# A change to a kernel

A Trainium2 kernel in raw Bass. Each change is traced through the code before it is run; then its result is given, and at the end why.

## The inputs

From the reference program:

~~~python
kernel_name = 'mk_flamingo_gated_d1_seqx_r2_4460f4'
~~~

The reference program's inputs, by name, type and shape:

~~~text
x: float32 [4, 1024, 512]
ctx_1024: float32 [4, 1024, 512]
g_xattn: float32 [1]
g_ffn: float32 [1]
L0_ffn_w_gate: float32 [1536, 512]
L0_ffn_w_up: float32 [1536, 512]
L0_ffn_w_down: float32 [512, 1536]
~~~

## The kernel

This version passes the check below. Parts that the changes do not touch are left out, as marked.

~~~python
from contextlib import ExitStack
import concourse.bass as bass
import numpy as np
from concourse import mybir
ALU = mybir.AluOpType
ACT = mybir.ActivationFunctionType
AX = mybir.AxisListType
F32 = mybir.dt.float32
F16 = mybir.dt.float16
I16 = mybir.dt.int16
U16 = mybir.dt.uint16
B, T, H, NH, HD, I = 4, 1024, 512, 16, 32, 1536
N = B * T
NT = N // 128
OT = I // 128
CC = H // 128
NCH = N // 512
MAGIC = 12582912.0
QMAX = 32767.0
SCALE = float(np.float32(1.0) / np.sqrt(np.float32(HD)))
QPOW, KPOW = 2.0 ** -5, 2.0 ** -6
NQ = B * NH // 4
NHALF = 2 * NQ
LEAD = 3
NXL, NWL, NWQ, NP = 7, 4, 2, 5
# ... lines 26 to 32 stand in the diff
        jobs.setdefault(n - 8, []).append(("load", n))
        jobs.setdefault(n - 4, []).append(("stat", n))
        if n % 8 == 7:
            jobs.setdefault(n - 2, []).append(("deviation", n // 8))
    return jobs
def gate_weight_jobs():
    jobs = {}
    def put(g, *job):
        jobs.setdefault(g, []).append(job)
    for k in range(OT):
        put(32 + 4 * k, "wload", 0, k)
        put(38 + 4 * k, "wmax", 0, k)
    put(83, "wscale", 0)
    put(85, "wscale_r", 0)
    put(87, "wall", 0)
    put(89, "wnorm_1", 0)
    put(91, "wnorm_2", 0)
    put(93, "wnorm_3", 0)
    for k in range(OT):
        put(90 + 8 * k, "wload", 0, 12 + k)
        put(100 + 8 * k, "wdivide", 0, k)
        put(106 + 8 * k, "wround", 0, k)
        put(108 + 8 * k, "wrounded", 0, k)
        put(110 + 8 * k, "wscaled", 0, k)
        put(115 + 8 * k, "wturn", 0, k)
        put(118 + 8 * k, "wstore", 0, k)
# ... lines 59 to 78 left out
class Step:
    def __init__(self, g):
# ... lines 81 to 98 left out
        if 0 <= p and p + 2 < NQ and w in (0, 2, 6, 8, 10, 14):
            k = (0, 2, 6, 8, 10, 14).index(w)
# ... lines 101 to 123 left out
        self.sum = (hf, s // 2) if last and s % 2 == 1 else (hf, {1: 0, 4: 2, 7: 1}[s]) if inside and s % 3 == 1 else None
# ... lines 125 to 147 left out
def all_steps():
# ... lines 149 to 152 left out
    for i, st in enumerate(steps):
# ... lines 154 to 161 left out
    cp, ot = u // OT, u % OT
# ... lines 163 to 171 left out
BESIDE_NO = {job: n for n, job in enumerate(BESIDE)}
def unit_uses():
    uses = [("turn", 0, 1), ("turn", 0, 0)]
    for st in STEPS:
        if st.maxima:
            uses += [("max", st.hm, 2 * st.im), ("max", st.hm, 2 * st.im + 1)]
        if st.out is not None:
            uses.append(("out", st.out))
        if st.turn is not None:
            uses.append(("turn", *st.turn))
        uses += [j for j in st.side if j[0] == "wturn"]
    return uses
UNIT_USES = unit_uses()
UNIT = {use: n for n, use in enumerate(UNIT_USES)}
def turn_no(p, w, half):
    return 4 * p + 2 * (w if p else 1 - w) + half + 1
def score_no(hf, kt, h):
    return 32 * hf + 4 * kt + h + 1
def max_no(hm, u):
    return 16 * hm + u + 1
def den_no(hf, n):
    return 3 * hf + n + 1
def sum_no(hf, n):
    return 3 * hf + (1, 3, 2)[n]
def rope_no(p, w):
    return 1 if p == 0 else 2 * p + w
def w_no(m, k):
    return 12 * m + k + 1
# ... lines 200 to 206 stand in the diff
        self.nc, self.at, self.end = nc, (nc.sbuf_base + 63) // 64 * 64, nc.sbuf_usable_end // 64 * 64
    def __call__(self, name, shape, dt):
        size = int(np.prod(shape[1:])) * {F32: 4, F16: 2, I16: 2, U16: 2}[dt]
        t = self.nc.alloc_sbuf_tensor_at(name, shape, dt, offset=self.at)
        self.at += (size + 63) // 64 * 64
        assert self.at <= self.end, (name, self.at, self.end)
        return t
class Kernel:
    def __init__(self, nc, ctx, x, ctx_in, gx, gf, wg, wu, wd, cos_d, sin_d, id_d, bias_d, out):
        self.nc = nc
        self.gx, self.gf, self.w_in = gx, gf, (wg, wu, wd)
        self.cos_d, self.sin_d, self.id_d, self.bias_d = cos_d, sin_d, id_d, bias_d
        self.xr = x.rearrange("b (i p) c -> b p i c", p=128)
        self.cr = ctx_in.rearrange("b (i p) c -> b p i c", p=128)
        self.x_rows = x.rearrange("b t c -> (b t) c")
        self.out_rows = out.rearrange("b t c -> (b t) c")
        self.x2_d = nc.dram_tensor("x2_scratch", (N, H), F32).ap()
        self.x2r = self.x2_d.rearrange("(b i p) c -> b p i c", b=B, p=128)
        self.bias_s = nc.dram_tensor("bias_scratch", (4 * NH, T), F16).ap()
        self.part_d = [[nc.dram_tensor(f"part{i}{j}_scratch", shape, F16).ap() for j, shape in enumerate(((2, 2, 128, 512), (2, 1, 128, T)))]
                       for i in range(2)]
        self.gate_d = nc.dram_tensor("gate_scratch", (OT, 128, N), F32).ap()
        self.up_d = nc.dram_tensor("up_scratch", (OT, 128, N), F32).ap()
        self.wt_d = [[nc.dram_tensor(f"wt{m}{j}_scratch", (128, OT, H), F16).ap() for j in range(2)] for m in range(3)]
        self.quad = quad = [ctx.enter_context(nc.psum_tensor(f"quad{i}", [128, 1024], F32)) for i in range(4)]
        self.score = [quad[2][:, 0:512], quad[2][:, 512:1024]]
        self.num, self.den = quad[3][:, 0:512], quad[3][:, 512:1024]
        A = Arena(nc)
        self.ident = A("ident", [128, 128], F32)
        self.gg = A("gg", [128, 2], F32)
        self.tg = A("tg", [128, 2], F32)
        self.half = A("half", [128, 8], F32)
        self.mv1 = A("mv1", [128, NT, 2], F32)
        self.mv2 = A("mv2", [128, NT, 2], F32)
        self.rs1 = A("rs1", [128, NT], F32)
        self.nm1 = A("nm1", [128, NT], F32)
        self.rs2 = A("rs2", [128, NT], F32)
# ... lines 244 to 256 stand in the diff
        self.ones = A("ones", [128, HD], F32)
        self.eps = A("eps", [128, 8], F32)
        self.one_half = A("one_half", [128, 8], F32)
        self.minus = A("minus", [128, 8], F32)
        self.seventh = A("seventh", [128, 1], F32)
        self.reach = A("reach", [128, NT, 2], F32)
        self.xg = [A(f"xg{i}", [128, 8, 128], F32) for i in range(4)]
        self.cg = [A(f"cg{i}", [128, 8, 128], F32) for i in range(3)]
        self.QA = [A(f"QA{i}", [128, 2, 4, 512], F16) for i in range(2)]
        self.KA = [A(f"KA{i}", [128, 4, T], F16) for i in range(2)]
        self.Pb = [A(f"P{i}", [128, 4, 512], F32) for i in range(NP)]
        at = A.at - 2 * 8192
        self.bias = nc.alloc_sbuf_tensor_at("bias", [32, T], F32, offset=at)
        self.biash = [nc.alloc_sbuf_tensor_at(f"biash{i}", [32, T], F16, offset=at + 4096 + 2048 * i) for i in range(2)]
        self.Ps = [A(f"Ps{i}", [128, 4, 512], F32) for i in range(3)]
        self.numT = A("numT", [128, 512], F32)
        self.denT = A("denT", [128, 512], F32)
        self.rdn = A("rdn", [128, 4, 4], F32)
        x2s_at = A.at
        self.x2s = A("x2s", [128, 8, 128], F32)
        self.cm = [A(f"cm{i}", [128, 32], F16) for i in range(2)]
        self.crow = [A(f"crow{i}", [32, 128], F16) for i in range(2)]
        self.st1 = [A(f"st1{i}", [128, 6], F32) for i in range(2)]
        self.st2 = A("st2", [128, 8, 4, 6], F32)
        self.rmx = A("rmx", [128, 8, 4], F32)
# ... lines 282 to 287 left out
        self.xl = [A(f"xl{i}", [128, H], F32) for i in range(NXL)]
        A.at = x_and_w
        self.wl = [A(f"wl{i}", [128, 512], F32) for i in range(3)]
        self.wq = [A(f"wq{i}", [128, 512], F32) for i in range(NWQ)]
        self.wh = [[A(f"wh{i}{j}", [128, 512], F16) for j in range(2)] for i in range(2)]
        self.wi = A("wi", [128, 512], I16)
        early = A.at
        self.xn = A("xn", [128, 8, 128], F32)
        self.t1 = [A(f"t1{i}", [128, 8, 128], F32) for i in range(2)]
        self.t2 = A("t2", [128, 8, 128], F32)
        self.hi = [A(f"hi{i}", [128, T], F16) for i in range(2)]
        self.lo = [A(f"lo{i}", [128, T], F16) for i in range(2)]
        gq_at = A.end - 2 * OT * N
        self.gq = nc.alloc_sbuf_tensor_at("gq", [128, OT, N], I16, offset=gq_at)
        A.at = early
        self.Wg = [A(f"Wg{i}", [128, OT, H], F16) for i in range(2)]
        self.xf = [A(f"xf{i}", [128, H], F32) for i in range(NXF)]
        A.at = start
        self.x_hi = A("x_hi", [128, CC, N], F16)
        self.x_lo = A("x_lo", [128, CC, N], F16)
        self.ev = [A(f"ev{i}", [128, GW], F32) for i in range(NEV)]
        after_x = A.at
        assert after_x <= gq_at <= early
        self.Wu = [[A(f"Wu{i}{j}", [128, 1, H], F16) for j in range(2)] for i in range(2)]
        gt_at = A.at
# ... lines 313 to 319 stand in the diff
        assert A.at <= gq_at
        A.at = start
        self.uf = [A(f"uf{i}", [128, GW], F32) for i in range(NUF)]
        self.uq = [A(f"uq{i}", [128, GW], I16) for i in range(NUQ)]
        self.oh = [A(f"oh{i}", [128, OT, 512], F16) for i in range(2)]
        self.ol = [A(f"ol{i}", [128, OT, 512], F16) for i in range(2)]
        self.oq = [A(f"oq{i}", [128, 512], I16) for i in range(2)]
        self.xr2 = [A(f"xr2{i}", [128, H], F32) for i in range(NXR)]
        assert A.at <= gt_at
# ... lines 329 to 335 stand in the diff
        self.d_cg = [sem(f"d_cg{i}") for i in range(3)]
        self.d_xg = [sem(f"d_xg{i}") for i in range(4)]
        self.d_xl = [sem(f"d_xl{i}") for i in range(NXL)]
        self.d_part = [sem(f"d_part{i}") for i in range(2)]
        self.d_st = [sem(f"d_st{i}") for i in range(2)]
        self.d_crow = [sem(f"d_crow{i}") for i in range(2)]
        self.d_x2s = sem("d_x2s")
        self.d_acc = [sem(f"d_acc{i}") for i in range(2)]
        self.d_wl = [sem(f"d_wl{i}") for i in range(NWL)]
        self.d_wh = [[sem(f"d_wh{i}{j}") for j in range(2)] for i in range(2)]
        self.d_Wg, self.d_Wd = sem("d_Wg"), sem("d_Wd")
        self.d_Wu = [sem(f"d_Wu{i}") for i in range(2)]
        self.d_xf = [sem(f"d_xf{i}") for i in range(NXF)]
        self.d_ev = [sem(f"d_ev{i}") for i in range(NEV)]
        self.d_gt = [sem(f"d_gt{i}") for i in range(NGT)]
        self.d_uf = [sem(f"d_uf{i}") for i in range(NUF)]
        self.d_xr = [sem(f"d_xr{i}") for i in range(NXR)]
        self.d_out = [sem(f"d_out{i}") for i in range(NXR)]
        self.pe_turn, self.pe_max = sem("pe_turn"), sem("pe_max")
        self.pe_score, self.pe_pv, self.pe_den = sem("pe_score"), sem("pe_pv"), sem("pe_den")
        self.pe_tden, self.pe_tnum, self.pe_wturn = sem("pe_tden"), sem("pe_tnum"), sem("pe_wturn")
        self.pe_tx, self.pe_prj, self.pe_down = sem("pe_tx"), sem("pe_prj"), sem("pe_down")
        self.a_tg, self.a_bias = sem("a_tg"), sem("a_bias")
        self.a_xn, self.a_hi, self.a_exp = sem("a_xn"), sem("a_hi"), sem("a_exp")
# ... lines 360 to 366 stand in the diff
        self.v_rec, self.v_x2, self.v_x2b = sem("v_rec"), sem("v_x2"), sem("v_x2b")
# ... lines 368 to 374 stand in the diff
        self.g_ropek = sem("g_ropek")
        self.g_sum, self.g_x2, self.g_r1, self.g_r2 = sem("g_sum"), sem("g_x2"), sem("g_r1"), sem("g_r2")
        self.g_wq = sem("g_wq")
        self.g_wsc, self.g_wdiv = sem("g_wsc"), sem("g_wdiv")
    def bank(self, use, half):
        return self.quad[UNIT[use] % 2][:, 512 * half:512 * half + 512]
    def bank_release(self, use, half):
        n = UNIT[use] - 2
        while n >= 0:
            kind, *a = UNIT_USES[n]
            if kind == "max":
                return self.v_max, max_no(*a)
            if kind == "out":
                return (self.v_x2 if half else self.v_rec), a[0] + 1
            if kind == "turn":
                return self.v_lo, turn_no(*a, half)
            if half == 0:
                return self.v_wl, w_no(*a)
            n -= 2
        return None
    def beside_bank(self, job):
        z = BESIDE_NO[job] % 2
        return self.quad[3][:, 512 * z:512 * z + 512]
    def beside_release(self, job):
        n = BESIDE_NO[job] - 2
        if n < 0:
            return None
        return (self.v_xlo, BESIDE[n][1] + 1) if BESIDE[n][0] == "x" else (self.v_wl, w_no(*BESIDE[n][1:]))
    def w_buffer(self, m, k):
        if m == 0:
            return k % 3, k // 3, (0, k - 3) if k >= 3 else None
        n = 24 * (m - 1) + k
        old = ((n - 4) // 24 + 1, (n - 4) % 24) if n >= 4 else (0, 21 + n) if n < 3 else None
        return n % 4, n // 4 + (8 if n % 4 < 3 else 0), old
    def w_tile(self, m, k):
        if m < 2:
            return self.w_in[m][128 * k:128 * k + 128, :]
        return self.w_in[2][128 * (k // 3):128 * (k // 3) + 128, 512 * (k % 3):512 * (k % 3) + 512]
    def scalar(self, k):
        return self.qs[:, k:k + 1]
def columns(p):
    return p // 4, slice(128 * (p % 4), 128 * (p % 4) + 128)
QS = {n: k for k, n in enumerate(
# ... lines 418 to 424 stand in the diff
Q_NO = {n: k + 1 for k, n in enumerate(Q_OPS)}
# ... lines 426 to 445 stand in the diff
        b, c = columns(p)
        if p >= 3:
            e.wait_ge(K.pe_pv, 16 * (p - 3) + 16)
        e.dma_start(K.cg[p % 3][:, :, :], K.cr[b, :, :, c]).then_inc(K.d_cg[p % 3], 16)
    def load_x_columns(p):
        b, c = columns(p)
        if p >= 4:
            e.wait_ge(K.g_x2, 2 * (p - 4) + 2)
        e.dma_start(K.xg[p % 4][:, :, :], K.xr[b, :, :, c]).then_inc(K.d_xg[p % 4], 16)
    def load_rows(n):
        if n >= NXL:
            e.wait_ge(K.v_st1, n - NXL + 1)
        e.dma_start(K.xl[n % NXL][:, :], K.x_rows[128 * n:128 * n + 128, :]).then_inc(K.d_xl[n % NXL], 16)
    def store_parts(p, w):
        e.wait_ge(K.a_hi, turn_no(p, w, 1))
        if p >= 2:
            e.wait_ge(K.d_st[p % 2], 112 * (p // 2))
        dst = [K.part_d[p % 2][w][n].rearrange("c r t -> r c t") for n in range(2)]
        n = (2, 1)[w]
        e.dma_start(dst[0], K.hi[w][:, :].rearrange("r (c t) -> r c t", c=n)).then_inc(K.d_part[w], 16)
        e.wait_ge(K.v_lo, turn_no(p, w, 1))
        e.dma_start(dst[1], K.lo[w][:, :].rearrange("r (c t) -> r c t", c=n)).then_inc(K.d_part[w], 16)
    def load_stack(p, w):
        if p >= 2:
            e.wait_ge(K.pe_score, score_no(2 * (p - 2) + 1, 7, 3))
# ... lines 471 to 473 left out
        for n, part in enumerate(((0, 0, 1), (0, 1, 0))[w]):
# ... lines 475 to 487 left out
        row = K.QA[p % 2][100:101, qc, :, :].rearrange("o h (n q) -> o (h n) q", q=128)
# ... lines 489 to 580 left out
    def store_projection(n, dst_d):
        ot, cp = n
        k = (12 * cp + ot) if dst_d is K.gate_d else 48 + 4 * ot + cp
        e.wait_ge(K.a_ev, k + 1)
        e.dma_start(dst_d[ot, :, 1024 * cp:1024 * cp + 1024], K.ev[k % NEV][:, :]).then_inc(K.d_ev[k % NEV], 16)
    def load_wu(ot):
        if ot == 0:
            e.wait_ge(K.pe_prj, 36)
# ... lines 589 to 592 left out
        if ot >= 2:
            e.wait_ge(K.pe_prj, 48 + 4 * (ot - 2) + 4)
# ... lines 595 to 598 left out
    for cp in range(4):
        for ot in range(OT):
# ... lines 601 to 610 left out
    def load_gate(n):
        cp, ot = n % 4, n // 4
        k = 12 * cp + ot
        e.wait_ge(K.d_ev[k % NEV], 16 * (k // NEV + 1))
        if n >= NGT:
            e.wait_ge(K.a_gq, n - NGT + 1)
        e.dma_start(K.gt[n % NGT][:, :], K.gate_d[ot, :, GW * cp:GW * cp + GW]).then_inc(K.d_gt[n % NGT], 16)
    load_gate(0)
    load_gate(1)
    for ot in range(OT):
        if ot + 1 < OT:
            load_wu(ot + 1)
        for cp in range(4):
# ... lines 624 to 634 left out
    def load_up(ot, sl, w):
        n = uf_uses[0]
        uf_uses[0] += 1
        if n >= NUF:
            if n - NUF < 48:
                e.wait_ge(K.a_uabs, n - NUF + 1)
# ... lines 641 to 643 left out
    def load_product(n):
        load_up(n // 4, slice(GW * (n % 4), GW * (n % 4) + GW), GW)
    def load_o(n):
        ch, ot = TODO[n]
# ... lines 648 to 652 left out
    for k in range(NEV):
        e.wait_ge(K.d_ev[k], 16 * 32)
    e.wait_ge(K.pe_prj, 96)
    for n in range(NUF - 1):
        load_product(n)
    for n in range(48):
        if n + NUF - 1 < 48:
            load_product(n + NUF - 1)
        if n == 26:
            e.wait_ge(K.v_g2, 48)
# ... lines 663 to 683 left out
def tensor_program(e, K):
# ... lines 685 to 728 left out
    before = None
# ... lines 730 to 781 left out
        before = st
# ... lines 783 to 793 left out
    def project(k, W, wslot, cp, nq, between):
        z = k % nq
        for h in range(2):
# ... lines 797 to 805 left out
            for n, (w_, x_, c) in enumerate(terms):
                mm = e.matmul(K.quad[z][:, 512 * h:512 * h + 512], w_[:, wslot, 128 * c:128 * c + 128], x_[:, c, c0:c0 + 512],
                              start=n == 0, stop=n == 11)
        mm.then_inc(K.pe_prj, 1)
# ... lines 810 to 812 left out
    for cp in range(4):
        for ot in range(OT):
# ... lines 815 to 822 left out
    for ot in range(OT):
        e.wait_ge(K.d_Wu[ot % 2], 32 * (ot // 2) + 32)
        for cp in range(4):
            project(48 + 4 * ot + cp, K.Wu[ot % 2], 0, cp, 4, ())
    for ch in range(NCH):
        k = ch % 2
        for i in range(4):
# ... lines 830 to 839 left out
            for ot in range(OT):
                if i == 0:
                    e.wait_ge(K.v_ol, OT * ch + ot + 1)
                for o, r in ((K.oh, 0), (K.ol, 0), (K.oh, 1)):
# ... lines 844 to 846 left out
def scalar_program(e, K):
    def normalize(p, first, last):
        b = p // 4
        for i in range(first, last):
# ... lines 851 to 858 left out
            e.activation(K.xn[:, i, :], K.xg[p % 4][:, i, :], ACT.Identity, scale=K.rs1[:, n:n + 1], bias=K.nm1[:, n:n + 1]).then_inc(K.a_xn, 1)
    def turned(p, w, half):
# ... lines 861 to 863 left out
        e.activation(K.hi[w][:, 512 * half:512 * half + 512], K.bank(("turn", p, w), half), ACT.Copy, scale=(QPOW, KPOW)[w]).then_inc(K.a_hi, 1)
    def exponent(hf, kt, h):
# ... lines 866 to 878 left out
        e.activation(K.Pb[pb][:, h, :], K.score[h % 2], ACT.Exp, scale=SCALE / (QPOW * KPOW)).then_inc(K.a_exp, 1)
    def high_weight(m, n, ps):
# ... lines 881 to 883 left out
        e.activation(K.wh[n % 2][0][:, :], ps, ACT.Copy).then_inc(K.a_wh, 1)
# ... lines 885 to 887 left out
    e.activation(K.biash[0][:, :], K.bias[:, :], ACT.Copy).then_inc(K.a_bias, 1)
# ... lines 889 to 892 left out
    for st in STEPS:
# ... lines 894 to 896 left out
        if st.num_out is not None:
# ... lines 898 to 903 left out
            e.activation(K.numT[:, :], K.num, ACT.Copy, scale=K.tg[:, 0:1]).then_inc(K.a_num, 1)
        if st.den_out is not None:
# ... lines 906 to 909 left out
            e.activation(K.denT[:, :], K.den, ACT.Copy).then_inc(K.a_den, 1)
# ... lines 911 to 916 left out
        for job in st.side:
            if job[0] == "wturn":
                high_weight(*job[1:], K.bank(job, 0))
            if job[0] == "wround":
                m, k = job[1:]
                e.wait_ge(K.g_wdiv, k + 1)
                if k > 0:
                    e.wait_ge(K.a_wi, 2 * k)
                e.activation(K.wi[:, :], K.wl[k % 3][:, :], ACT.Copy).then_inc(K.a_wi, 1)
            if job[0] == "wrounded":
                m, k = job[1:]
                e.wait_ge(K.a_wi, 2 * k + 1)
                e.activation(K.wl[k % 3][:, :], K.wi[:, :], ACT.Copy).then_inc(K.a_wi, 1)
            if job[0] == "wnorm_1":
                e.wait_ge(K.v_all, ALL_NO["w0"])
                e.activation(K.wmx[:, 2:3], K.wmx[:, 1:2], ACT.Copy, scale=1.0 / 256.0).then_inc(K.a_wn, 1)
            if job[0] == "wnorm_3":
                e.wait_ge(K.v_wsc, 4)
                e.activation(K.wsc[:, :], K.wsc[:, :], ACT.Copy, scale=K.wmx[:, 3:4]).then_inc(K.a_wn, 1)
        for p, i in st.norm:
            normalize(p, i, i + 1)
    def high_x(n):
        e.wait_ge(K.pe_tx, n + 1)
        src = K.beside_bank(("x", n)).rearrange("p (a n) -> p a n", a=4)
        e.activation(K.x_hi[:, :, 128 * n:128 * n + 128], src, ACT.Copy, bias=-MAGIC).then_inc(K.a_xhi, 1)
# ... lines 942 to 948 stand in the diff
    for n in range(4):
        high_x(n)
    for cp in range(4):
        for ot in range(OT):
            if cp == ot == 0:
                for n in range(4, 8):
                    high_x(n)
            evict(12 * cp + ot, 3)
            if x_tile(12 * cp + ot) is not None:
                high_x(x_tile(12 * cp + ot))
            for job in TILE_JOBS.get(12 * cp + ot, []):
                if job[0] == "wturn":
                    high_weight(*job[1:], K.beside_bank(job))
    sg, rg, ru = K.scalar(QS["sg"]), K.scalar(QS["rg"]), K.scalar(QS["ru"])
    def view(n):
        return K.gq[:, n // 4, GW * (n % 4):GW * (n % 4) + GW]
    def sigmoid(n, i):
        if i >= NSG:
            e.wait_ge(K.v_sgq, i - NSG + 1)
            if i - NSG < 48:
                e.wait_ge(K.v_gmax, i - NSG + 1)
        e.activation(K.sgm[n % NSG][:, :], view(n), ACT.Sigmoid, scale=sg).then_inc(K.a_sig, 1)
    e.wait_ge(K.v_q, Q_NO["g_r"])
    for ot in range(OT):
        for cp in range(4):
            evict(48 + 4 * ot + cp, 4)
            for n in GATE_PLAN[4 * ot + cp]:
                if n < 48:
                    e.wait_ge(K.d_gt[n % NGT], 16 * (n // NGT) + 16)
# ... lines 978 to 992 stand in the diff
        e.wait_ge(K.d_uf[uf_uses % NUF], 16 * (uf_uses // NUF) + 16)
        if n >= NUQ:
            e.wait_ge(K.v_pmax, n - NUQ + 1)
        e.activation(K.uq[n % NUQ][:, :], K.uf[uf_uses % NUF][:, :], ACT.Abs, scale=ru).then_inc(K.a_uabs, 1)
# ... lines 997 to 1007 stand in the diff
        if n >= NUQ:
            e.wait_ge(K.v_oq, n - NUQ + 1)
        else:
            e.wait_ge(K.v_pmax, 48)
        e.activation(K.uq[n % NUQ][:, 0:512], K.uf[u % NUF][:, 0:512], ACT.Copy, scale=ru).then_inc(K.a_uq, 1)
    def high_o(n):
        ch, ot = TODO[n]
        e.wait_ge(K.v_oq, n + 1)
        if ch >= 2 and ot == 0:
            e.wait_ge(K.pe_down, 4 * (ch - 2) + 4)
        e.activation(K.oh[ch % 2][:, ot, :], K.oq[n % 2][:, :], ACT.Copy).then_inc(K.a_oh, 1)
    quantize_up(0)
    for n in range(len(TODO)):
        if n + 1 < len(TODO):
            quantize_up(n + 1)
        high_o(n)
def vector_program(e, K):
    def row_stats(m):
        e.wait_ge(K.d_xl[m % NXL], 16 * (m // NXL) + 16)
        e.bn_stats(K.st1[m % 2][:, :], K.xl[m % NXL][:, :]).then_inc(K.v_st1, 1)
        e.wait_ge(K.v_st1, m + 1)
        e.bn_aggr(K.mv1[:, m, :], K.st1[m % 2][:, :]).then_inc(K.v_mv1, 1)
    def row_max(hm, u):
        cm = K.cm[hm % 2]
        e.wait_ge(K.pe_max, max_no(hm, u))
# ... lines 1033 to 1037 left out
        e.tensor_reduce(cm[:, u:u + 1], K.quad[UNIT["max", hm, u] % 2][:, :], AX.X, ALU.max).then_inc(K.v_max, 1)
# ... lines 1039 to 1044 left out
    def low_part(p, w, half):
# ... lines 1046 to 1049 left out
        e.scalar_tensor_tensor(K.lo[w][:, c], K.bank(("turn", p, w), half), (QPOW, KPOW)[w], K.hi[w][:, c], ALU.mult, ALU.subtract).then_inc(K.v_lo, 1)
    def centre_x(n):
# ... lines 1052 to 1054 left out
        e.tensor_scalar(K.xf[n % NXF][:, :], K.xf[n % NXF][:, :], K.mv2[:, n, 0:1], K.rs2[:, n:n + 1], ALU.subtract, ALU.mult).then_inc(K.v_xc, 1)
# ... lines 1056 to 1071 left out
    e.tensor_tensor(o1, v, cb, ALU.mult).then_inc(K.v_rope0, 1)
    e.wait_ge(K.g_rope, 1)
    e.tensor_tensor(o2[:, :, :, 0:16], v[:, :, :, 16:32], sb[:, :, :, 0:16], ALU.mult).then_inc(K.v_rope0, 1)
    e.tensor_tensor(o2[:, :, :, 16:32], v[:, :, :, 0:16], sb[:, :, :, 16:32], ALU.mult).then_inc(K.v_rope0, 1)
# ... lines 1076 to 1080 left out
    def everywhere(out, column, name):
        n = ALL_NO[name] - ALL
        e.tensor_reduce(K.spread[:, :], column.to_broadcast([128, 32]).unsqueeze(2), AX.X, ALU.max).then_inc(K.v_all, 1)
        e.wait_ge(K.v_all, n + 1)
        for i in range(4):
            e.transpose(K.turned[:, 32 * i:32 * i + 32], K.spread[32 * i:32 * i + 32, :]).then_inc(K.v_all, 1)
        e.wait_ge(K.v_all, n + 5)
        for i in range(4):
            e.tensor_reduce(out[32 * i:32 * i + 32, :], K.turned[:, :], AX.X, ALU.max).then_inc(K.v_all, 1)
    def weight_now(job):
        what, m = job[:2]
        wm = K.wmx
        if what == "wmax":
# ... lines 1094 to 1098 left out
            e.tensor_reduce(K.wsc[:, 16 * k:16 * k + 16], K.wl[z][:, :].rearrange("p (b e) -> p b e", e=32), AX.X, ALU.max,
                            apply_absolute_value=True).then_inc(K.v_wmax, 1)
        elif what == "wscale" and m > 0:
            e.wait_ge(K.v_wmax, 12 * m + 12)
            e.tensor_scalar(K.wsc[:, :], K.wsc[:, :], 1.0 / 7.0, 1e-12, ALU.mult, ALU.max).then_inc(K.v_wsc, 1)
            e.wait_ge(K.v_wsc, wsc_no(m, 1))
            e.reciprocal(K.wrc[:, :], K.wsc[:, :]).then_inc(K.v_wsc, 1)
            e.tensor_reduce(wm[:, 4 * m:4 * m + 1], K.wsc[:, :], AX.X, ALU.max).then_inc(K.v_wsc, 1)
        elif what == "wscale_r":
            e.wait_ge(K.g_wsc, 2)
            e.tensor_reduce(K.wsc[:, :], K.wpair[:, :, :], AX.X, ALU.max).then_inc(K.v_wsc, 1)
            e.wait_ge(K.v_wsc, 1)
            e.reciprocal(K.wrc[:, :], K.wsc[:, :]).then_inc(K.v_wsc, 1)
            e.tensor_reduce(wm[:, 0:1], K.wsc[:, :], AX.X, ALU.max).then_inc(K.v_wsc, 1)
# ... lines 1113 to 1118 left out
        elif what == "wnorm":
            e.wait_ge(K.v_all, ALL_NO[f"w{m}"])
            e.tensor_scalar(wm[:, 4 * m + 2:4 * m + 3], wm[:, 4 * m + 1:4 * m + 2], 1.0 / 256.0, None, ALU.mult).then_inc(K.v_wsc, 1)
# ... lines 1122 to 1124 left out
            e.tensor_scalar(K.wsc[:, :], K.wsc[:, :], wm[:, 4 * m + 3:4 * m + 4], None, ALU.mult).then_inc(K.v_wsc, 1)
# ... lines 1126 to 1131 left out
    def round_weight(m, k):
# ... lines 1133 to 1136 left out
        e.tensor_tensor(blk, blk, rb, ALU.mult).then_inc(K.v_wmul, 1)
        e.wait_ge(K.v_wmul, w_no(m - 1, k))
        e.tensor_scalar(K.wl[z][:, :], K.wl[z][:, :], MAGIC, MAGIC, ALU.add, ALU.subtract).then_inc(K.v_wrnd, 1)
    def aggregate(b):
# ... lines 1141 to 1143 left out
        e.tensor_reduce(K.ya[0][:, :], K.rmx[:, :, :], AX.X, ALU.max).then_inc(K.v_mv2, 1)
        e.tensor_reduce(K.ya[1][:, :], K.rmn[:, :, :], AX.X, ALU.min).then_inc(K.v_mv2, 1)
# ... lines 1146 to 1149 left out
    for st in STEPS:
# ... lines 1151 to 1153 left out
        if st.out is not None:
# ... lines 1155 to 1167 left out
            e.tensor_tensor(y.rearrange("p i (h d) -> p i h d", d=HD), num, K.rdn[:, :, :].unsqueeze(3).to_broadcast([128, 4, 4, HD]),
                            ALU.mult).then_inc(K.v_x2, 1)
# ... lines 1170 to 1182 left out
        if st.ffn_loads:
            for n in range(NXF):
                centre_x(n)
        for job in st.side:
            if job[0] == "stat":
                row_stats(job[1])
            elif job[0] in ("wmax", "wscale_r", "wall", "wnorm_2"):
                weight_now(job)
        if st.sum is not None and st.hf == NHALF - 1:
            n = st.sum[1]
            e.wait_ge(K.a_exp, score_no(st.hf, st.s, 3))
            e.wait_ge(K.pe_den, den_no(st.hf - 1, n) if n < 2 else den_no(st.hf, n - 2))
            e.tensor_tensor(K.Ps[n % 2][:, :, :], K.Pb[(st.g - 1) % NP][:, :, :], K.Pb[st.g % NP][:, :, :], ALU.add).then_inc(K.v_sum, 1)
        if st.stats is not None:
            p, qc, part = st.stats
            g, c = p % 4, slice(4 * qc, 4 * qc + 4)
            if part == 0:
                if (p, qc) == (NQ - 1, 1):
                    e.wait_ge(K.v_x2b, 1)
                else:
                    e.wait_ge(K.g_x2, 2 * p + qc + 1)
                for i in range(4 * qc, 4 * qc + 4):
                    e.bn_stats(K.st2[:, i, g, :], K.x2s[:, i, :]).then_inc(K.v_st2, 1)
            else:
                o, op = (K.rmx, ALU.max) if part == 1 else (K.rmn, ALU.min)
                e.tensor_reduce(o[:, c, g], K.x2s[:, c, :], AX.X, op).then_inc(K.v_st2, 1)
# ... lines 1209 to 1215 stand in the diff
        e.wait_ge(K.v_all, ALL_NO[name])
        return K.red[:, k + 1:k + 2]
    def quant_scale(b, f, names, ops):
        v, s, r0, r = (sc[n] for n in names)
        e.tensor_scalar(v, b, f, 1.0 / QMAX, ALU.mult, ALU.mult).then_inc(K.v_q, 1)
        e.wait_ge(K.v_q, Q_NO[ops[0]])
        e.tensor_scalar(s, v, 1e-12, None, ALU.max).then_inc(K.v_q, 1)
        e.wait_ge(K.v_q, Q_NO[ops[1]])
        e.reciprocal(r0, s).then_inc(K.v_q, 1)
        e.wait_ge(K.v_q, Q_NO[ops[2]])
        e.tensor_tensor(r, r0, f, ALU.mult).then_inc(K.v_q, 1)
    e.wait_ge(K.g_r2, R2 * B)
    e.tensor_reduce(K.mxt[:, 0:NT], K.reach[:, :, :], AX.X, ALU.max).then_inc(K.v_ymax, 1)
    e.wait_ge(K.v_ymax, 1)
    e.tensor_tensor(K.ymax[:, :], K.mxt[:, 0:NT], K.rs2[:, :], ALU.mult).then_inc(K.v_ymax, 1)
    e.wait_ge(K.v_ymax, 2)
    b0 = global_max(K.ymax[:, :], "x_row")
    e.tensor_scalar(sc["sx"], b0, 1.0 / QMAX, 1e-12, ALU.mult, ALU.max).then_inc(K.v_q, 1)
    e.wait_ge(K.v_q, Q_NO["x_s"])
    e.reciprocal(sc["rx"], sc["sx"]).then_inc(K.v_q, 1)
    e.tensor_tensor(sc["fg"], sc["sx"], K.wmx[:, 2:3], ALU.mult).then_inc(K.v_q, 1)
    def quant_x(n):
        if n == 0:
            e.wait_ge(K.v_q, Q_NO["x_r"])
        e.wait_ge(K.v_xc, n + 1)
        e.tensor_scalar(K.xf[n % NXF][:, :], K.xf[n % NXF][:, :], sc["rx"], MAGIC, ALU.mult, ALU.add).then_inc(K.v_xq, 1)
    def low_x(n):
        src = K.beside_bank(("x", n)).rearrange("p (a n) -> p a n", a=4)
        c = slice(128 * n, 128 * n + 128)
        e.wait_ge(K.a_xhi, n + 1)
        e.scalar_tensor_tensor(K.x_lo[:, :, c], src, MAGIC, K.x_hi[:, :, c], ALU.subtract, ALU.subtract).then_inc(K.v_xlo, 1)
# ... lines 1247 to 1252 stand in the diff
        low_x(n)
        if n >= 2:
            centre_x(n + 2)
            quant_x(n + 2)
    for n in (6, 7):
        centre_x(n)
        quant_x(n)
    for cp in range(4):
        for ot in range(OT):
            if cp == ot == 0:
# ... lines 1263 to 1268 stand in the diff
                    centre_x(n - 1)
                    quant_x(n - 1)
                if 2 <= ot < 10:
                    low_x(n - 2)
            for job in TILE_JOBS.get(12 * cp + ot, []):
                if job[0] == "wturn":
                    low_weight(*job[1:], K.beside_bank(job))
                elif job[0] == "wround":
                    round_weight(*job[1:])
                else:
# ... lines 1279 to 1289 stand in the diff
        e.wait_ge(K.a_sig, i + 1)
        e.tensor_scalar(K.sgq[n % NSG][:, :], K.sgm[n % NSG][:, :], 65536.0, 65535.0, ALU.mult, ALU.min).then_inc(K.v_sgq, 1)
    def gated(n):
        round_sigmoid(n, 48 + n)
        e.wait_ge(K.v_sgq, 48 + n + 1)
        e.scalar_tensor_tensor(view(n), K.sgq[n % NSG][:, :], sc["r2"], view(n), ALU.mult, ALU.mult).then_inc(K.v_g2, 1)
    for ot in range(OT):
        for cp in range(4):
# ... lines 1298 to 1341 stand in the diff
    e.wait_ge(K.v_q, Q_NO["u_s"])
    e.tensor_tensor(sc["fo"], sc["s2"], sc["su"], ALU.mult).then_inc(K.v_q, 1)
    e.wait_ge(K.v_q, Q_NO["fo"])
    quant_scale(bo, sc["fo"], ("ov", "so", "orr", "ro"), ("o_v", "o_s", "o_r0"))
    e.tensor_scalar(sc["fin"], sc["so"], K.wmx[:, 10:11], K.tg[:, 1:2], ALU.mult, ALU.mult).then_inc(K.v_q, 1)
    e.wait_ge(K.v_q, Q_NO["fin"])
    def make_oq(n):
        ch, ot = TODO[n]
        e.wait_ge(K.a_uq, n + 1)
        if n >= 2:
            e.wait_ge(K.a_oh, n - 1)
            e.wait_ge(K.v_ol, n - 1)
        e.scalar_tensor_tensor(K.oq[n % 2][:, :], K.uq[n % NUQ][:, 0:512], sc["ro"], K.gq[:, ot, 512 * ch:512 * ch + 512], ALU.mult, ALU.mult).then_inc(K.v_oq, 1)
    def low_o(n):
        ch, ot = TODO[n]
        e.wait_ge(K.a_oh, n + 1)
        e.tensor_tensor(K.ol[ch % 2][:, ot, :], K.oq[n % 2][:, :], K.oh[ch % 2][:, ot, :], ALU.subtract).then_inc(K.v_ol, 1)
    def make_o(n):
        if n == 0:
            make_oq(0)
        if n + 1 < len(TODO):
            make_oq(n + 1)
        low_o(n)
    for n in range(OT):
        make_o(n)
    for ch in range(NCH):
        for i in range(4):
# ... lines 1369 to 1377 left out
            e.scalar_tensor_tensor(xr, ps, sc["fin"], xr, ALU.mult, ALU.add).then_inc(K.v_out, 1)
def gpsimd_program(e, K):
    cb = K.cos[:, :, :].unsqueeze(2).to_broadcast([128, 8, 4, HD])
    sb = K.sin[:, :, :].unsqueeze(2).to_broadcast([128, 8, 4, HD])
    def rope(p, w, part):
# ... lines 1383 to 1386 left out
        if part == 0:
# ... lines 1388 to 1395 left out
            e.tensor_tensor(o1, v, cb, ALU.mult)
        elif part == 1:
# ... lines 1398 to 1401 left out
            e.tensor_tensor(o2[:, :, :, 0:16], v[:, :, :, 16:32], sb[:, :, :, 0:16], ALU.mult)
            mm = e.tensor_tensor(o2[:, :, :, 16:32], v[:, :, :, 0:16], sb[:, :, :, 16:32], ALU.mult)
# ... lines 1404 to 1425 left out
    def deviation(nw, var, rs, sem, base):
        step_of(nw[0][:, :], var, K.eps[:, :], ALU.add, sem, base + 1)
        step_of(nw[1][:, :], nw[0][:, :], K.half[:, :], ALU.pow, sem, base + 2)
        step_of(nw[2][:, :], nw[1][:, :], nw[1][:, :], ALU.mult, sem, base + 3)
        step_of(nw[3][:, :], nw[2][:, :], nw[0][:, :], ALU.mult, sem, base + 4)
        step_of(nw[2][:, :], nw[3][:, :], K.half[:, :], ALU.mult, sem, base + 5)
        step_of(nw[3][:, :], nw[2][:, :], K.one_half[:, :], ALU.add, sem, base + 6)
        step_of(rs, nw[1][:, :], nw[3][:, :], ALU.mult, sem, base + 7)
    def deviation_1(b):
# ... lines 1435 to 1439 left out
        step_of(K.nwt[0][:, :], K.mv1[:, c, 0], K.rs1[:, c], ALU.mult, K.g_r1, R1 * b + 8)
        step_of(K.nm1[:, c], K.nwt[0][:, :], K.minus[:, :], ALU.mult, K.g_r1, R1 * b + 9)
# ... lines 1442 to 1448 left out
    def weight(job):
        if job[0] == "wscale" and job[1] == 0:
            e.wait_ge(K.v_wmax, 12)
            e.memset(K.wpair[:, :, 1], 1e-12).then_inc(K.g_wsc, 1)
            e.tensor_tensor(K.wpair[:, :, 0], K.wsc[:, :], K.seventh[:, :].to_broadcast([128, 192]), ALU.mult).then_inc(K.g_wsc, 1)
        elif job[0] == "wdivide":
# ... lines 1455 to 1460 left out
            e.tensor_tensor(blk, blk, K.wrc[:, 16 * k:16 * k + 16].unsqueeze(2).to_broadcast([128, 16, 32]), ALU.mult).then_inc(K.g_wdiv, 1)
        elif job[0] == "wscaled":
            m, k = job[1:]
            blk = K.wl[K.w_buffer(m, 12 + k)[0]][:, :].rearrange("p (b e) -> p b e", e=32)
            scale = K.wsc[:, 16 * k:16 * k + 16].unsqueeze(2).to_broadcast([128, 16, 32])
# ... lines 1466 to 1475 left out
            e.tensor_tensor(K.wq[k % NWQ][:, :].rearrange("p (b e) -> p b e", e=32), blk, scale, ALU.mult).then_inc(K.g_wq, 1)
    deviation_1(0)
    for st in STEPS:
# ... lines 1479 to 1493 left out
        if st.sum is not None and st.hf < NHALF - 1:
            hf, n = st.sum
# ... lines 1496 to 1510 left out
        K = Kernel(nc, ctx, x, ctx_in, gx, gf, wg, wu, wd, cos_d, sin_d, id_d, bias_d, out)
# ... lines 1512 to 1528 left out
def constants():
# ... lines 1530 to 1536 left out
    row = slope.astype(np.float32).astype(np.float64)[:, None] * (np.arange(T) - (T - 1))[None, :] / SCALE
    part = lambda a: (a.astype(np.float32).view(np.uint32) & np.uint32(0xFFFFF000)).view(np.float32)
    top = part(row)
    rest = part(row - top)
    return {"cos": tab(cos), "sin": tab(sin), "ident": np.eye(128, dtype=np.float32),
            "alibi": np.concatenate([top, rest], axis=0)}
# ... lines 1543 to 1557 left out
~~~

## The check

Each version is built for the chip and then run in the instruction-level simulator with its race detector on. The run must end, and the outputs must be finite and agree with the reference within bounds. A version can fail by a data race, a semaphore race, a deadlock, NaN or inf, wrong values, a read of memory that it has not written, or a refusal by the build. The simulator fills memory that was never written with NaN and refuses most reads of bytes that still belong to an earlier tile. The race detector takes semaphore waits and drains, with what follows from them, as order. Queue order serves between TensorE's matmuls and transposes, except in the row-tile case below; on another engine it does not order a compute instruction's write after an earlier compute instruction's read, whatever the distance. It also counts as data races, when nothing orders them, two engines on one PSUM bank and 32-partition quadrant, reads included; two matmuls from different row tiles of one tiling mode into one bank and quadrant; and two Pool instructions in which different Q7 cores both read or both write the same 16 partitions, the cores being counted from each operand's start partition. A wait on an engine's compute instruction covers its earlier compute instructions. Most reads of SBUF or PSUM bytes last written under another tensor's name are refused, padding included.

## Change 1, to the kernel above

~~~diff
--- before.py
+++ after.py
@@ -26,7 +26,7 @@
 NXF, NEV, GW = 4, 3, 1024
 NGT, NSG = 3, 2
 NUF, NUQ, NXR = 4, 3, 3
-LATE = 14
+LATE = 6
 def layer_norm_jobs():
     jobs = {}
     for n in range(8, NT):
@@ -200,7 +200,7 @@
 def wsc_no(m, n):
     return n if m == 0 else 4 + 6 * (m - 1) + n
 ALL = 9
-ALL_NO = {n: ALL * (k + 1) for k, n in enumerate(("w0", "x_row", "w1", "w2", "g_row", "h_row", "u_row", "o_row"))}
+ALL_NO = {n: ALL * (k + 1) for k, n in enumerate(("w0", "x_row", "w1", "w2", "g_row", "s_row", "h_row", "u_row", "o_row"))}
 R1, R2 = 9, 9
 class Arena:
     def __init__(self, nc):
@@ -244,13 +244,17 @@
         self.nwt = [A(f"nwt{i}", [128, 8], F32) for i in range(4)]
         self.nwu = [A(f"nwu{i}", [128, 8], F32) for i in range(4)]
         self.ymax = A("ymax", [128, NT], F32)
-        self.red = A("red", [128, 10], F32)
+        self.red = A("red", [128, 12], F32)
         self.spread = A("spread", [128, 32], F32)
         self.turned = A("turned", [32, 128], F32)
         self.qs = A("qs", [128, 24], F32)
         self.wmx = A("wmx", [128, 12], F32)
         self.mxt = A("mxt", [128, 48], F32)
-        self.mxg = A("mxg", [128, 48], F32)
+        self.mxs = A("mxs", [128, 48], F32)
+        self.mxg = A("mxg", [128, 49], F32)
+        self.top = A("top", [128, 1], I16)
+        self.tops = A("tops", [128, 1], F32)
+        self.topq = A("topq", [128, 1], U16)
         start = A.at
         self.cos = A("cos", [128, 8, HD], F32)
         self.sin = A("sin", [128, 8, HD], F32)
@@ -313,7 +317,6 @@
         self.gt = [A(f"gt{i}", [128, GW], F32) for i in range(NGT)]
         self.sgm = [A(f"sgm{i}", [128, GW], F32) for i in range(NSG)]
         self.sgq = [A(f"sgq{i}", [128, GW], U16) for i in range(NSG)]
-        self.gab = [A(f"gab{i}", [128, GW], I16) for i in range(2)]
         assert A.at <= gq_at
         A.at = gt_at
         self.Wd = [A(f"Wd{i}", [128, OT, H], F16) for i in range(2)]
@@ -329,7 +332,7 @@
         A.at = x2s_at
         self.wl.append(A("wl3", [128, 512], F32))
         self.prt = [self.ol[0][:, 4 * i:4 * i + 4, :].rearrange("p a n -> p (a n)").bitcast(F32) for i in range(2)]
-        self.pab = [self.ol[1][:, 2 * i:2 * i + 2, :].rearrange("p a n -> p (a n)").bitcast(I16) for i in range(2)]
+        self.pab = [self.ol[1][:, 2 * i:2 * i + 2, :].rearrange("p a n -> p (a n)").bitcast(I16) for i in range(4)]
         def sem(name):
             return ctx.enter_context(nc.semaphore(name))
         self.d_id, self.d_g, self.d_cs, self.d_bias = sem("d_id"), sem("d_g"), sem("d_cs"), sem("d_bias")
@@ -360,7 +363,7 @@
         self.a_num, self.a_den, self.a_wh = sem("a_num"), sem("a_den"), sem("a_wh")
         self.a_wn, self.a_wi = sem("a_wn"), sem("a_wi")
         self.a_xhi, self.a_ev, self.a_gq = sem("a_xhi"), sem("a_ev"), sem("a_gq")
-        self.a_sig, self.a_gab, self.a_uabs = sem("a_sig"), sem("a_gab"), sem("a_uabs")
+        self.a_sig, self.a_top, self.a_uabs = sem("a_sig"), sem("a_top"), sem("a_uabs")
         self.a_pab, self.a_uq, self.a_oh = sem("a_pab"), sem("a_uq"), sem("a_oh")
         self.v_aux, self.v_bias, self.v_st1, self.v_mv1 = sem("v_aux"), sem("v_bias"), sem("v_st1"), sem("v_mv1")
         self.v_rope0, self.v_lo, self.v_max, self.v_cm, self.v_row = sem("v_rope0"), sem("v_lo"), sem("v_max"), sem("v_cm"), sem("v_row")
@@ -368,7 +371,7 @@
         self.v_sum, self.v_st2, self.v_mv2, self.v_ymax = sem("v_sum"), sem("v_st2"), sem("v_mv2"), sem("v_ymax")
         self.v_wmax, self.v_wsc, self.v_wmul, self.v_wrnd = sem("v_wmax"), sem("v_wsc"), sem("v_wmul"), sem("v_wrnd")
         self.v_wl, self.v_xc, self.v_xq, self.v_xlo = sem("v_wl"), sem("v_xc"), sem("v_xq"), sem("v_xlo")
-        self.v_mx, self.v_sgq, self.v_gab, self.v_gmax = sem("v_mx"), sem("v_sgq"), sem("v_gab"), sem("v_gmax")
+        self.v_mx, self.v_sgq, self.v_top, self.v_gmax = sem("v_mx"), sem("v_sgq"), sem("v_top"), sem("v_gmax")
         self.v_g2, self.v_q, self.v_pab, self.v_pmax = sem("v_g2"), sem("v_q"), sem("v_pab"), sem("v_pmax")
         self.v_oq, self.v_ol, self.v_out, self.v_all = sem("v_oq"), sem("v_ol"), sem("v_out"), sem("v_all")
         self.g_half, self.g_ones, self.g_rope, self.g_ropes = sem("g_half"), sem("g_ones"), sem("g_rope"), sem("g_ropes")
@@ -418,7 +421,7 @@
     ("sx", "rx", "fg", "fu", "gv", "sg", "gr", "rg", "f2", "g2v", "s2", "g2r", "r2",
      "uv", "su", "ur", "ru", "fo", "ov", "so", "orr", "ro", "fin"))}
 Q_OPS = ("x_row", "x_s", "x_r", "fg", "fu",
-         "g_row", "g_v", "g_s", "g_r0", "g_r", "f2",
+         "g_row", "g_v", "g_s", "g_r0", "g_r", "f2", "s_row",
          "h_row", "h_v", "h_s", "h_r0", "h_r",
          "u_row", "u_v", "u_s", "u_r0", "u_r",
          "o_row", "fo", "o_v", "o_s", "o_r0", "o_r", "fin")
@@ -426,20 +429,19 @@
 def gate_plan():
     plan, done = [], 0
     for step in range(1, 49):
-        until = 48 * step // 28 if step <= 28 else 48 + (48 - LATE) * (step - 28) // 20
+        until = 48 * step // 25 if step <= 25 else 48 + (48 - LATE) * (step - 25) // 23
         plan.append(range(done, until))
         done = until
     assert done == 96 - LATE
     return plan
 GATE_PLAN = gate_plan()
-GAB_ON_ACT = [n % 12 in (0, 2, 5, 7, 10) for n in range(48)]
 PAB_ON_ACT = [n % 16 * 11 % 16 < 11 for n in range(48)]
-def gab_no(n):
-    return sum(GAB_ON_ACT[i] == GAB_ON_ACT[n] for i in range(n + 1))
+def mx_no(k):
+    return 2 * k + 2 if k < 48 else 49 + k
 def pab_no(n):
     return sum(PAB_ON_ACT[i] == PAB_ON_ACT[n] for i in range(n + 1))
 def g2_tail():
-    return range(48 - LATE, 52 - LATE), {n: 52 - LATE + n // 2 for n in range(48) if n % 2 == 1 and 52 - LATE + n // 2 < 48}
+    return range(48 - LATE, 50 - LATE), {2 * i + 1: 50 - LATE + i for i in range(LATE - 2)}
 TODO = [(ch, ot) for ch in range(NCH) for ot in range(OT)]
 def sync_program(e, K):
     def load_context(p):
@@ -942,7 +944,7 @@
     def evict(k, nq):
         e.wait_ge(K.pe_prj, k + 1)
         if k >= NEV:
-            e.wait_ge(K.v_mx, k - NEV + 1)
+            e.wait_ge(K.v_mx, mx_no(k - NEV))
             e.wait_ge(K.d_ev[k % NEV], 16 * (k // NEV))
         e.activation(K.ev[k % NEV][:, :], K.quad[k % nq][:, :], ACT.Copy).then_inc(K.a_ev, 1)
     e.wait_ge(K.d_x2s, 16 * NQ)
@@ -978,15 +980,25 @@
                     e.activation(view(n), K.gt[n % NGT][:, :], ACT.Copy, scale=rg).then_inc(K.a_gq, 1)
                     e.wait_ge(K.a_gq, n + 1)
                     sigmoid(n, n)
-                    if GAB_ON_ACT[n]:
-                        if n >= 2:
-                            e.wait_ge(K.v_gmax, n - 1)
-                        e.activation(K.gab[n % 2][:, :], view(n), ACT.Abs).then_inc(K.a_gab, 1)
+                    if n == 1:
+                        e.wait_ge(K.v_all, ALL_NO["s_row"])
+                        e.activation(K.top[:, :], K.red[:, 11:12], ACT.Copy, scale=rg).then_inc(K.a_top, 1)
+                        e.wait_ge(K.a_top, 1)
+                        e.activation(K.tops[:, :], K.top[:, :], ACT.Sigmoid, scale=sg).then_inc(K.a_top, 1)
                 else:
                     sigmoid(n - 48, n)
+    def gate_abs(n):
+        if PAB_ON_ACT[n]:
+            e.wait_ge(K.v_g2, n + 1)
+            if n >= 4:
+                e.wait_ge(K.v_pmax, n - 3)
+            e.activation(K.pab[n % 4], view(n), ACT.Abs).then_inc(K.a_pab, 1)
     first, beside = g2_tail()
     for n in first:
         sigmoid(n, 48 + n)
+    e.wait_ge(K.pe_prj, 96)
+    for n in range(3):
+        gate_abs(n)
     e.wait_ge(K.v_q, Q_NO["u_r"])
     uf_uses = 0
     for n in range(48):
@@ -997,11 +1009,8 @@
         uf_uses += 1
         if n in beside:
             sigmoid(beside[n], 48 + beside[n])
-        if PAB_ON_ACT[n]:
-            e.wait_ge(K.v_g2, n + 1)
-            if n >= 2:
-                e.wait_ge(K.v_pmax, n - 1)
-            e.activation(K.pab[n % 2], view(n), ACT.Abs).then_inc(K.a_pab, 1)
+        if n + 3 < 48:
+            gate_abs(n + 3)
     def quantize_up(n):
         u = 48 + n
         e.wait_ge(K.d_uf[u % NUF], 16 * (u // NUF) + 16)
@@ -1209,7 +1218,7 @@
     aggregate(B - 1)
     sc = {n: K.scalar(k) for n, k in QS.items()}
     def global_max(src, name):
-        k = 2 * ("x_row", "g_row", "h_row", "u_row", "o_row").index(name)
+        k = 2 * ("x_row", "g_row", "h_row", "u_row", "o_row", "s_row").index(name)
         e.tensor_reduce(K.red[:, k:k + 1], src, AX.X, ALU.max).then_inc(K.v_q, 1)
         e.wait_ge(K.v_q, Q_NO[name])
         everywhere(K.red[:, k + 1:k + 2], K.red[:, k:k + 1], name)
@@ -1247,6 +1256,8 @@
     def largest(k, col):
         e.wait_ge(K.a_ev, k + 1)
         e.tensor_reduce(K.mxt[:, col:col + 1], K.ev[k % NEV][:, :], AX.X, ALU.max, apply_absolute_value=True).then_inc(K.v_mx, 1)
+    def highest(k, col):
+        e.tensor_reduce(K.mxs[:, col:col + 1], K.ev[k % NEV][:, :], AX.X, ALU.max).then_inc(K.v_mx, 1)
     for n in range(NXF):
         quant_x(n)
     for n in range(4):
@@ -1263,6 +1274,7 @@
                 for n in range(4, 8):
                     low_x(n)
             largest(12 * cp + ot, 4 * ot + cp)
+            highest(12 * cp + ot, 4 * ot + cp)
             if cp < 3:
                 n = 8 * cp + 8 + ot
                 if 1 <= ot < 9:
@@ -1279,11 +1291,12 @@
                     weight_now(job)
     e.wait_ge(K.v_wsc, wsc_no(1, 6))
     e.tensor_tensor(sc["fu"], sc["sx"], K.wmx[:, 6:7], ALU.mult).then_inc(K.v_q, 1)
-    e.wait_ge(K.v_mx, 48)
+    e.wait_ge(K.v_mx, mx_no(47))
     bg = global_max(K.mxt[:, :], "g_row")
     e.wait_ge(K.v_q, Q_NO["fu"])
     quant_scale(bg, sc["fg"], ("gv", "sg", "gr", "rg"), ("g_v", "g_s", "g_r0"))
     e.tensor_scalar(sc["f2"], sc["sg"], 1.0 / 65536.0, None, ALU.mult).then_inc(K.v_q, 1)
+    global_max(K.mxs[:, :], "s_row")
     def view(n):
         return K.gq[:, n // 4, GW * (n % 4):GW * (n % 4) + GW]
     def round_sigmoid(n, i):
@@ -1298,44 +1311,46 @@
             largest(48 + 4 * ot + cp, 4 * ot + cp)
             for n in GATE_PLAN[4 * ot + cp]:
                 if n < 48:
-                    k, z = n % NSG, n % 2
+                    k = n % NSG
                     round_sigmoid(n, n)
-                    if GAB_ON_ACT[n]:
-                        e.wait_ge(K.a_gab, gab_no(n))
-                    else:
-                        e.scalar_tensor_tensor(K.gab[z][:, :], view(n), -1.0, view(n), ALU.mult, ALU.max).then_inc(K.v_gab, 1)
-                        e.wait_ge(K.v_gab, gab_no(n))
                     e.wait_ge(K.v_sgq, n + 1)
-                    e.tensor_tensor_reduce(out=K.sgm[k][:, :], in0=K.gab[z][:, :], in1=K.sgq[k][:, :], scale=1.0, scalar=0.0, op0=ALU.mult,
+                    e.tensor_tensor_reduce(out=K.sgm[k][:, :], in0=view(n), in1=K.sgq[k][:, :], scale=-1.0, scalar=0.0, op0=ALU.mult,
                                            op1=ALU.max, accum_out=K.mxg[:, n:n + 1]).then_inc(K.v_gmax, 1)
                 else:
                     if n == 48:
+                        e.wait_ge(K.a_top, 2)
+                        e.tensor_scalar(K.topq[:, :], K.tops[:, :], 65536.0, 65535.0, ALU.mult, ALU.min).then_inc(K.v_top, 1)
+                        e.wait_ge(K.v_top, 1)
+                        e.tensor_tensor(K.mxg[:, 48:49], K.top[:, :], K.topq[:, :], ALU.mult).then_inc(K.v_top, 1)
+                        e.wait_ge(K.v_top, 2)
                         e.wait_ge(K.v_gmax, 48)
                         b2 = global_max(K.mxg[:, :], "h_row")
                         e.wait_ge(K.v_q, Q_NO["f2"])
                         quant_scale(b2, sc["f2"], ("g2v", "s2", "g2r", "r2"), ("h_v", "h_s", "h_r0"))
                         e.wait_ge(K.v_q, Q_NO["h_r"])
                     gated(n - 48)
-    e.wait_ge(K.v_mx, 96)
+    e.wait_ge(K.v_mx, mx_no(95))
     bu = global_max(K.mxt[:, :], "u_row")
     quant_scale(bu, sc["fu"], ("uv", "su", "ur", "ru"), ("u_v", "u_s", "u_r0"))
     first, beside = g2_tail()
     for n in first:
         gated(n)
     for n in range(48):
-        z = n % 2
+        z = n % 4
         if n in beside:
             gated(beside[n])
         if PAB_ON_ACT[n]:
             e.wait_ge(K.a_pab, pab_no(n))
         else:
             e.wait_ge(K.v_g2, n + 1)
-            if n >= 2:
-                e.wait_ge(K.v_pmax, n - 1)
+            if n >= 4:
+                e.wait_ge(K.v_pmax, n - 3)
             e.scalar_tensor_tensor(K.pab[z], view(n), -1.0, view(n), ALU.mult, ALU.max).then_inc(K.v_pab, 1)
             e.wait_ge(K.v_pab, pab_no(n))
         e.wait_ge(K.a_uabs, n + 1)
-        e.tensor_tensor_reduce(out=K.prt[z], in0=K.uq[n % NUQ][:, :], in1=K.pab[z], scale=1.0, scalar=0.0, op0=ALU.mult,
+        if n >= 2:
+            e.wait_ge(K.v_pmax, n - 1)
+        e.tensor_tensor_reduce(out=K.prt[n % 2], in0=K.uq[n % NUQ][:, :], in1=K.pab[z], scale=1.0, scalar=0.0, op0=ALU.mult,
                                op1=ALU.max, accum_out=K.mxt[:, n:n + 1]).then_inc(K.v_pmax, 1)
     e.wait_ge(K.v_pmax, 48)
     bo = global_max(K.mxt[:, :], "o_row")
~~~

### Trace

1. Hunks in order.
- `LATE` goes from 14 to 6. `ALL_NO` gains "s_row" before "h_row".
- Arena: `red` grows to 12 columns and `mxg` to 49. `mxs`, `top`, `tops`, `topq` are new. `gab` is removed, and `pab` has 4 slots in `ol[1]`.
- Semaphores: `a_gab`/`v_gab` become `a_top`/`v_top`. `Q_OPS` gains "s_row" after "f2".
- `gate_plan` constants, `mx_no` and `g2_tail` change.
- Scalar: `evict` waits `mx_no`, `top`/`tops` are made at n == 1, and `gate_abs` runs three ahead.
- Vector: `highest` is added, the gate maximum uses `scale=-1.0`, column 48 is built from `top`, and `pab` and `prt` waits change.

2. Space. Growth before `start` is `mxs` 192, `mxg` 64 and three 64-byte columns, 448 bytes; `red` stays at 64. Under `assert A.at <= gq_at` the tail was start + 81920 + 12288 + 8192 + 4096 + 4096 (`gab`), and 4096 of that goes. `Wd` from `gt_at` takes 24576, the same as gt+sgm+sgq, so this assert gains slack. On the other side, the printed tensors up to `xf` give about 195,000 bytes with an estimate for lines 282-287, which are left out, against roughly 208 KiB usable. That is not near the limit.

3. Plan. `until` at step 25 is 48; at step 48 it is 48 + 42*23//23 = 90 = 96 - 6, so the assert holds. Step 1 gives gate 0, step 2 gives gates 1 and 2. `g2_tail` gives range(42, 44) and {1: 44, 3: 45, 5: 46, 7: 47}. Gated tiles 0..41, 42, 43, 44..47 each occur once, in order, so `v_g2 >= n + 1` names tile n.

4. `v_mx`. In the gate loop `largest` then `highest` make 2k+1 and 2k+2, and `mx_no(k)` is 2k+2. For k = 48 the count is 97 = 49+48; for k = 95 it is 144. Does `evict(k)` overwrite `ev[k % 3]` under `highest`? It waits `mx_no(k - NEV)`, the later reader. `highest` has no wait of its own, but `largest` just before it on Vector waits `a_ev, k + 1`. Covered.

5. `s_row`. `global_max(K.mxs, "s_row")` uses k = 10, so red 10 and 11 of 12. `mx_no(47)` = 96, waited earlier, covers the last `highest`. In `v_q` order, `quant_scale` makes g_v, g_s, g_r0, g_r, then f2, then s_row, matching `Q_OPS`. Each `everywhere` makes 1+4+4 = 9, and s_row ends at 54. The previous `global_max` waits its full count before returning, so `spread` and `turned` are free for reuse.

6. `top`. Scalar waits `v_all` 54, then Copy scaled by `rg` into I16, waits `a_top` 1, then Sigmoid. The bytes it reads, `red[:, 11:12]`, are written by the last reductions of `everywhere`. Vector issues these before its up loop and needs nothing of Scalar's n == 1, so no cycle. Vector waits `a_top` 2, writes `topq`, waits `v_top` 1, multiplies, waits 2, then reduces 49 columns, all written by then.

7. Is the maximum still right? Columns 0..47 hold max(0, -(g*s)), covering the negative side. On the positive side g*sigmoid(g) rises with g, and scaling plus rounding is monotone, so the largest element is the rounded global maximum times its own rounded sigmoid. If all gates were negative, column 48 would be negative and lose. The meaning of `scale=-1.0` as a factor on the product is taken from the operand's name; the Trainium skill does not say. VectorE computes in fp32, and the old product had the same I16 and U16 inputs.

8. Removed `gab` waits: what still orders the reduction's read of `view(n)`? Scalar waits `a_gq` n+1 before `sigmoid`, and `round_sigmoid` waits `a_sig` n+1, so the write is behind it. Its output `sgm[k]` was read by `round_sigmoid`; `e.wait_ge(K.v_sgq, n + 1)` remains between. For n = 2, sgq[0] is rewritten after reduction 0: Scalar's sigmoid 2 waited `v_gmax` 1, and `a_sig` 3 carries that. In `gated(n)`, `sgq` was last read by gated(n-2), which the `v_sgq` wait in gated(n-1) covers. In-place writes to `view(n)` come after `v_gmax` 48 and `a_sig`.

9. `pab` bytes from `start`: uf 16384, uq 6144, oh 24576, ol[0] 12288, so ol[1] begins at 59392. `pab[0..2]` fill 59392..65536, the end of `x_lo`; `pab[3]` is 65536..67584, the head of `ev[0]`. Does `gate_abs(0)` or `gate_abs(2)` overtake PE reads of `x_lo`? `e.wait_ge(K.pe_prj, 96)` precedes them. Vector's own pab[1], n = 1, is after `mx_no(95)`, which goes back through `a_ev` 96 to `pe_prj` 96.

10. `pab[3]` over `ev[0]`: `PAB_ON_ACT[3]` is 33 % 16 = 1, so Scalar writes it inside the trip n = 0. Vector's reads of ev are behind `v_q` u_r. The store DMA of k = 93 may be in flight until `d_ev` reaches 512. Sync waits `16 * 32` on every `d_ev` before the first `load_product`, and Scalar's trip 0 waits `d_uf[0]` before reaching `gate_abs(3)`. The order holds.

11. Slot reuse: pab n waits `v_pmax` n-3, i.e. reduction n-4, on both engines. For n = 5 on Scalar, at trip 2, it needs `v_pmax` 2: reductions 0 and 1 need `a_uabs` 1 and 2, done in trips 0 and 1, and pab 0, 1. In general trip m waits `v_pmax` m, which needs only earlier trips; the last, m = 44, needs 44. `prt[n % 2]` is guarded by the new `v_pmax` n-1 wait. `low_o` overwrites `ol` after `v_pmax` 48.

12. Deadlock in the tail: sigmoid(42), i = 90, waits `v_sgq` 89, made by gated(40) in the up loop. Sigmoid(44), i = 92, in trip 1 waits 91, made by gated(42) before Vector's loop. Vector's trip 1 gated(44) waits `a_sig` 93, which needs no later Vector work. `gate_abs(0..2)` need `v_g2` up to 3, long made. `Wd` overlays `sgm`/`sgq`; Sync waits `v_g2` 48 at n == 26, and gated(47) is in trip 7.

13. Sync's gate loading, lines 624 to 634, is left out, so its pace against the new plan cannot be checked. `load_gate` itself waits `a_gq` n-2, which Scalar makes in order.

14. Weighing: no printed line yields a fault. The riskiest new access is `pab[3]` over `ev[0]`, closed by `e.wait_ge(K.d_ev[k], 16 * 32)` through Scalar's `d_uf` wait. Residual doubt lies in the sign scale and the unseen Sync lines. The forecast is a pass.

Verdict before the run: it passes the check (chance of passing: 86 in 100).

### Result

The version passed the check. It also gave the right result on a Trainium2 chip.

## Why change 1 passed

A near version failed with a data race:

~~~text
RaceCondition: Single-core race (core 0)
WRITE(ol0_185) without proper synchronization with prior op WRITE(ol0_185) which is DVE instruction #1826, but this WRITE is only synchronized with DVE instructions through #1825.
Prior Instruction I-15729 : DVE TENSOR_TENSOR_REDUCE_MULT_MAX wait:S[a_uabs]>=14 out=[dt.float32@ol0_185_set+1024:[[3072, 128], [1, 1024]], dt.float32@mxt_72_set+13:[[48, 128], [1, 1]]] in=[dt.int16@uq1_181_set:[[1024, 128], [1, 1024]], dt.int16@ol1_186_set+1024:[[6144, 128], [1, 1024]], 0, 1] isa_opcode=174 verify=True op_name=TENSOR_TENSOR_REDUCE_MULT_MAX rd1_en=True subdim=0 shape=CustomDveShape.TTSS imm2=0.0 row=1 perf_max=0 stateful=False 
[cut]
~~~

From that version to this one:

~~~diff
--- before.py
+++ after.py
@@ -1349,4 +1349,6 @@
             e.wait_ge(K.v_pab, pab_no(n))
         e.wait_ge(K.a_uabs, n + 1)
+        if n >= 2:
+            e.wait_ge(K.v_pmax, n - 1)
         e.tensor_tensor_reduce(out=K.prt[n % 2], in0=K.uq[n % NUQ][:, :], in1=K.pab[z], scale=1.0, scalar=0.0, op0=ALU.mult,
                                op1=ALU.max, accum_out=K.mxt[:, n:n + 1]).then_inc(K.v_pmax, 1)
~~~

The weak place is `K.prt[n % 2]`. The change gives `pab` four slots, so the `pab` wait falls from `n - 1` to `n - 3`, while `prt` keeps two. Under the old code that `pab` wait, made by Vector itself or by Scalar and passed on through `a_pab`, also ordered `prt`. The added `e.wait_ge(K.v_pmax, n - 1)` now does.

The near version lacks that wait. Its message names the prior writer: `a_uabs` >= 14 and `mxt` + 13 make it n = 13, writing `prt[1]` in `ol0`. The second writer is not named; likely it is n = 15.

Tile 15's absolute value is Scalar's, after `v_pmax` 12. The last count Scalar reaches before `a_uabs` 16 is 13, covering reduction 12, because gate_abs(17) is not on Scalar. Vector's wait on its own `v_pab` for n = 13 covers only instructions before reduction 13, matching "through #1825".

The earlier trips that such luck could have missed, 2, 5, 8 and 11, each follow a trip whose `v_pab` wait covers the reduction in question.

The rule comes from the message: two Vector writes to the same bytes need a wait or an explicit drain between them, and queue order did not serve. The near version on a chip: not run; no printed line reads `prt`.

The trace in hindsight. Step 11 decided it: "`prt[n % 2]` is guarded by the new `v_pmax` n-1 wait" names the line whose absence failed the near version. It gave that one clause and did not ask what the `n - 3` wait leaves open; step 14 ranked `pab[3]` over `ev[0]` as riskier instead.

Recounted: 448 bytes of growth, 90 = 96 - 6, `v_mx` 97 and 144, `v_all` 54, offsets 59392 and 65536.

Step 2's total of about 195,000 bytes is an estimate over left-out lines; the build settles it. Step 7 guessed the meaning of `scale=-1.0`. Step 13 rested on left-out Sync lines; the run ended, which settles that doubt for this schedule.

To carry over. When one buffer's ring is deepened and its slot wait is relaxed, list every other buffer of the loop that the old wait also ordered, here a two-slot scratch output on the same engine, and find the line that orders each now.
